# A change to a kernel

A Trainium2 kernel in raw Bass. Each change is traced through the code before it is run; then its result is given, and at the end why.

## The inputs

From the reference program:

~~~python
kernel_name = 'mk_flamingo_gated_d1_seqx_r8_c08eb0'
~~~

The reference program's inputs, by name, type and shape:

~~~text
x: float32 [64, 64, 128]
ctx_512: float32 [64, 64, 64]
g_xattn: float32 [1]
g_ffn: float32 [1]
L0_xattn_Wq: float32 [128, 128]
L0_xattn_bq: float32 [128]
L0_xattn_Wk: float32 [64, 128]
L0_xattn_bk: float32 [128]
L0_xattn_Wv: float32 [64, 128]
L0_xattn_bv: float32 [128]
L0_ffn_Wr: float32 [128, 8]
L0_ffn_br: float32 [8]
L0_ffn_W1: float32 [8, 128, 512]
L0_ffn_W2: float32 [8, 512, 128]
~~~

## The kernel

This version passes the check below. Parts that the changes do not touch are left out, as marked.

~~~python
from contextlib import ExitStack
import concourse.bass as bass
from concourse import mybir
P = 128
F32 = mybir.dt.float32
BF16 = mybir.dt.bfloat16
I32 = mybir.dt.int32
ALU = mybir.AluOpType
ACT = mybir.ActivationFunctionType
AX = mybir.AxisListType
LN_EPS = 1e-5
GT = 4
CREDIT = 2
LEAD = 4
RING = 6
SHIFT, RSTD, SCALE, TOKEN, ROW = 128, 129, 130, 131, 132
def nth(g, last=None):
    if isinstance(g, int):
        g = max(g if last is None else min(g, last), -CREDIT)
    return g + 1 + CREDIT
def attention_moe(nc, x, ctx_in, g_xattn, g_ffn, Wq, bq, Wk, bk, Wv, bv, Wr, br, W1, W2, out):
    B, S, D = x.shape
    KD = ctx_in.shape[2]
    KA = KD + 1
    E, _, F = W1.shape
    N = B * S
    TILES = N // P
    NG = TILES // GT
    FC = F // P
    FFN_TILES = (N + E * (P - 1)) // P
# ... lines 31 to 34 left out
    assert D == P and S == 64 and KD == 64 and GT * P == 512 and NG % 2 == 0 and NG > LEAD and F == 512
    assert (E - 1) * REGION // P < 256
    assert ROW == D + 4 and SPARE < E
    scratch = nc.dram_tensor("scratch", (E * REGION + SPARE * P, ROW), F32, kind="Internal").ap()
# ... lines 39 to 41 left out
    with ExitStack() as stack:
        def sb(name, shape, dt=F32):
            return stack.enter_context(nc.sbuf_tensor(name, shape, dt))
        def sem(name):
            return stack.enter_context(nc.semaphore(name))
        x_all = sb("x_all", [P, TILES * D])
        w1_sb = sb("w1_sb", [P, E * F])
        w2_sb = sb("w2_sb", [P, E * FC * D])
        wq_sb = sb("wq_sb", [P, D])
        wk_sb = sb("wk_sb", [KA, D])
        wv_sb = sb("wv_sb", [KA, D])
        wvg_sb = sb("wvg_sb", [KA, D + 1])
        bq_col = sb("bq_col", [P, 1])
        wr_sb = sb("wr_sb", [P, E])
        br_sb = sb("br_sb", [P, E])
        gates = sb("gates", [P, 2])
        tanh_gates = sb("tanh_gates", [P, 2])
        ident = sb("ident", [P, P])
# ... lines 60 to 66 stand in the diff
        wqT_sb = sb("wqT_sb", [P, D])
        wkT_sb = sb("wkT_sb", [P, KA])
# ... lines 69 to 74 stand in the diff
        stats1 = sb("stats1", [P, TILES, 6])
        stats2 = sb("stats2", [P, GT, 6])
        mv2 = [sb(f"mv2_{i}", [P, GT, 2]) for i in range(2)]
        xn = [sb(f"xn_{i}", [P, GT, D]) for i in range(2)]
        xnT = [sb(f"xnT_{i}", [P, GT * P]) for i in range(2)]
        ctxT = [sb(f"ctxT_{i}", [KA, GT * P]) for i in range(2)]
        qT = [sb(f"qT_{i}", [KA, GT * P]) for i in range(2)]
        rowmax = sb("rowmax", [P, GT])
        shifted = [sb(f"shifted_{i}", [P, GT, S]) for i in range(2)]
        probs = [sb(f"probs_{i}", [P, GT, P]) for i in range(2)]
# ... lines 85 to 96 stand in the diff
        onehot = [sb(f"onehot_{i}", [P, GT, E], BF16) for i in range(2)]
        group_sum = sb("group_sum", [P, E])
        so_far = [sb(f"so_far_{i}", [P, E], BF16) for i in range(2)]
        place_of = sb("place_of", [P, GT, E])
        pad_rows = sb("pad_rows", [P, ROW])
        multiples = sb("multiples", [1, E, TILES])
        tile_no = sb("tile_no", [1, TABLE * TW, E])
        tile_row = sb("tile_row", [1, TABLE * TW])
        ones_e = sb("ones_e", [1, E])
        counts = sb("counts", [1, E])
        pad_at = sb("pad_at", [1, E], I32)
# ... lines 108 to 117 left out
        tok = [sb(f"tok_{i}", [P, ROW]) for i in range(RING)]
        tokn = [sb(f"tokn_{i}", [P, D]) for i in range(2)]
        toknT = [sb(f"toknT_{i}", [P, P]) for i in range(2)]
        w1_now = [sb(f"w1_now_{i}", [P, F]) for i in range(2)]
        hT = [sb(f"hT_{i}", [P, F]) for i in range(2)]
        bank_xT = stack.enter_context(nc.psum_tensor("bank_xT", [P, 512], F32))
        bank_ctx = stack.enter_context(nc.psum_tensor("bank_ctx", [P, 512], F32))
        bank_q = stack.enter_context(nc.psum_tensor("bank_q", [P, 512], F32))
        bank_s = stack.enter_context(nc.psum_tensor("bank_s", [P, 512], F32))
        bank_p = stack.enter_context(nc.psum_tensor("bank_p", [P, 512], F32))
        bank_m = stack.enter_context(nc.psum_tensor("bank_m", [P, 512], F32))
        banks_o = stack.enter_context(nc.psum_tensor("banks_o", [P, 2, 512], F32))
        s_ps = bank_s[:, 0:GT * S].rearrange("p (t k) -> p t k", t=GT)
        lg_ps = bank_ctx[:, 0:GT * E].rearrange("p (t e) -> p t e", t=GT)
        pf_ps = bank_ctx[:, GT * E:2 * GT * E].rearrange("p (t e) -> p t e", t=GT)
# ... lines 133 to 139 stand in the diff
        x_in = [sem("x_in0"), sem("x_in1"), sem("x_in_rest")]
        ctx_in_sem = [sem("ctx_in0"), sem("ctx_in1")]
        attn_w_in, route_w_in, expert_w_in = sem("attn_w_in"), sem("route_w_in"), sem("expert_w_in")
# ... lines 143 to 167 stand in the diff
            sem("table_ready"), sem("pads_written"))
        pads_ready = sem("pads_ready")
        tok_in = [sem(f"tok_in{i}") for i in range(RING)]
        tok_out = [sem(f"tok_out{i}") for i in range(RING)]
        ffn_dve = tokn_ready, toknT_copied, y_added = stages("tokn_ready", "toknT_copied", "y_added")
        ffn_pe = toknT_done, h_done, y_done = stages("toknT_done", "h_done", "y_done")
        gelu_done, w1_copied = sem("gelu_done"), sem("w1_copied")
        def steps(eng, body):
            for k in range(LEAD):
                body(k, k // 2, k % 2)
# ... lines 178 to 185 stand in the diff
        def tiles(eng, body, iteration=None, last=None):
            with eng.Fori(0, LOOPS) as i:
                if iteration:
                    iteration(i)
                for u in range(RING):
                    body(i * RING + u, i, u)
            if last:
                last()
            for j in range(LOOPS * RING, FFN_TILES):
                body(j, LOOPS, j % RING)
        def give_credit(eng, sems):
            for s in sems:
                eng.sem_inc(s, CREDIT)
        def wait_apart(eng, s, count):
            eng.wait_ge(s, count)
            eng.sem_inc(wait_over, 1)
        block = stack.enter_context(nc.Block())
        @block.sync
        def _(sp):
            def load_x(g0, g1, which):
                sp.dma_start(x_all[:, g0 * GT * D:g1 * GT * D].rearrange("p (t d) -> p t d", d=D),
                             x_tok[:, g0 * GT:g1 * GT, :]).then_inc(x_in[which], 16)
            def load_ctx(g, p):
                sp.dma_start(ctx_sb[p][:, :, 0:KD], ctx_tok[:, bass.ds(g * GT, GT), :]).then_inc(ctx_in_sem[p], 16)
            def load_expert(e):
                sp.dma_start(w1_sb[:, bass.ds(e * F, F)], W1.rearrange("e p f -> p e f")[:, bass.ds(e, 1), :]
                             .rearrange("p a f -> p (a f)")).then_inc(expert_w_in, 16)
                sp.dma_start(w2_sb[:, bass.ds(e * F, F)].rearrange("p (c d) -> p c d", d=D),
                             W2.rearrange("e (c p) d -> p (e c) d", p=P)[:, bass.ds(e * FC, FC), :]
# ... lines 215 to 219 left out
            sp.dma_start(wk_sb[KD:KA, :], bk.rearrange("(a d) -> a d", a=1)).then_inc(attn_w_in, 16)
            sp.dma_start(wv_sb[0:KD, :], Wv).then_inc(attn_w_in, 16)
            sp.dma_start(wv_sb[KD:KA, :], bv.rearrange("(a d) -> a d", a=1)).then_inc(attn_w_in, 16)
# ... lines 223 to 226 left out
            load_x(2, NG, 2)
            load_ctx(1, 1)
            sp.dma_start(wr_sb[:], Wr).then_inc(route_w_in, 16)
            sp.dma_start(br_sb[:], br.partition_broadcast(P)).then_inc(route_w_in, 16)
            for e in range(E - NG + 2):
                load_expert(e)
            with sp.Fori(1, NG // 2) as i:
                for u in (0, 1):
                    g = i * 2 + u
                    sp.wait_ge(mix_done, nth(g - 2))
                    load_ctx(g, u)
                    load_expert(g + (E - NG))
            sp.wait_ge(pads_ready, 1)
            sp.dma_start(scratch[E * REGION:E * REGION + SPARE * P, :].rearrange("(t p) c -> p t c", p=P),
                         pad_rows[:].unsqueeze(1).broadcast_to([P, SPARE, ROW])).then_inc(spare_written, 16)
# ... lines 242 to 244 left out
            for e in range(E):
                at = sp.snap(regs[e], min_val=e * REGION, max_val=e * REGION + N)
                sp.dma_start(scratch[bass.ds(at, P), :], pad_rows[:]).then_inc(pads_written, 16)
# ... lines 248 to 252 left out
            def tile_rows(i, n):
                sp.reg_load(at_regs[0:n], tile_at[0:1, bass.ds(i * TW, n)])
                return [sp.snap(r, min_val=0, max_val=E * REGION + (SPARE - 1) * P) for r in at_regs[0:n]]
            def load_tile(at, u):
                sp.dma_start(tok[u][:], scratch[bass.ds(at, P), :]).then_inc(tok_in[u], 16)
# ... lines 258 to 260 left out
                for u, at in enumerate(tile_rows(i, RING)):
                    sp.wait_ge(tok_out[u], i * 16)
                    load_tile(at, u)
            for u, at in enumerate(tile_rows(LOOPS, FFN_TILES - LOOPS * RING)):
                sp.wait_ge(tok_out[u], LOOPS * 16)
                load_tile(at, u)
            for u in range(RING):
                sp.wait_ge(tok_out[u], 16 * (LOOPS + (u < FFN_TILES - LOOPS * RING)))
        @block.gpsimd
        def _(pool):
            give_credit(pool, by_pool)
# ... lines 272 to 311 stand in the diff
                           allow_small_or_imprecise_dtypes=True)
            nc.gpsimd.iota(tile_row[:], [[RING * P, TABLE], [P, TW]], base=0, channel_multiplier=0,
                           allow_small_or_imprecise_dtypes=True)
            nc.gpsimd.iota(region_of[:], [[REGION, E]], base=0, channel_multiplier=0,
                           allow_small_or_imprecise_dtypes=True)
            nc.gpsimd.memset(ones_e[:], 1.0).then_inc(table_consts, 1)
            def norm2(g):
# ... lines 319 to 342 stand in the diff
                if g >= 1:
                    pool.wait_ge(rstd2_ready, nth(g - 1))
                    scatter_rows(g - 1)
            def scatter_tile(j, i, u):
                wait_apart(pool, y_added, nth(j))
                nc.gpsimd.indirect_dma_start(
                    out=out_tok, out_offset=bass.IndirectOffsetOnAxis(ap=tok[u][:, TOKEN:ROW].bitcast(I32), axis=0),
                    in_=tok[u][:, 0:D], in_offset=None, bounds_check=N - 1, oob_is_err=False).then_inc(tok_out[u], 16)
            tiles(pool, scatter_tile)
        @block.scalar
        def _(act):
            give_credit(act, by_act)
            act.sem_inc(gelu_done, CREDIT)
            act.wait_ge(attn_w_in, 16 * 8)
            nc.scalar.activation(tanh_gates[:], gates[:], ACT.Tanh).then_inc(gates_ready, 1)
            def body(k, i, u):
                def evacuate(dst, src, filled, freed, copied, g):
# ... lines 360 to 393 stand in the diff
                    act.wait_ge(qT_done, nth(k))
                    act.wait_ge(scores_done, nth(k - 2))
                    nc.scalar.activation(qT[u][:], bank_q[0:KA, :], ACT.Identity,
                                         bias=bqk_sb[:, 0:1]).then_inc(qT_copied, 1)
            act.wait_ge(folded_copied, 2)
            steps(act, body)
            def gelu(j, i, u):
                act.wait_ge(h_done, nth(j))
                act.wait_ge(y_done, nth(j - 2))
                nc.scalar.activation(hT[u % 2][:], h_ps[u % 2][:], ACT.Gelu).then_inc(gelu_done, 1)
            tiles(act, gelu)
        @block.vector
        def _(dve):
            give_credit(dve, by_dve)
            give_credit(dve, ffn_dve)
            def fold_weights():
                dve.wait_ge(attn_w_in, 16 * 8)
                dve.wait_ge(gates_ready, 1)
                nc.vector.tensor_scalar(wvg_sb[:, 0:D], wv_sb[:], tanh_gates[0:KA, 0:1], None, ALU.mult)
                nc.vector.memset(wvg_sb[0:KD, D:D + 1], 0.0)
                nc.vector.memset(wvg_sb[KD:KA, D:D + 1], 1.0).then_inc(wv_ready, 1)
                dve.wait_ge(wT_ready, 1)
                nc.vector.tensor_copy(wqT_sb[:], wT_ps)
                nc.vector.tensor_copy(wkT_sb[:], wkT_ps).then_inc(wT_copied, 1)
# ... lines 418 to 425 stand in the diff
                for t in range(2 * GT):
                    last = nc.vector.bn_stats(stats1[:, i * 2 * GT + t, :], x_of(i * 2, t))
                last.then_inc(bn1, 1)
                dve.wait_ge(bn1, i + 1)
# ... lines 430 to 445 stand in the diff
                dve.wait_ge(max_done, g + 1)
# ... lines 447 to 472 stand in the diff
                    dve.wait_ge(routing, g * ROUTING + n)
                wide = [P, GT, E]
                dve.wait_ge(exp_ready, nth(g))
                link(nc.vector.tensor_scalar(one_plus[:], exp_neg[:], 1.0, None, ALU.add), 1)
                link(nc.vector.tensor_reduce(least[:], one_plus[:], AX.X, ALU.min), 2)
                link(nc.vector.tensor_tensor(is_max[:], one_plus[:], least[:].broadcast_to(wide), ALU.is_equal), 3)
                link(nc.vector.tensor_tensor(rank_max[:], is_max[:], first_wins[:], ALU.mult), 4)
                link(nc.vector.tensor_reduce(best[:], rank_max[:], AX.X, ALU.max), 5)
                dve.wait_ge(prefix_done, nth(g - 1))
# ... lines 482 to 493 stand in the diff
            def body(k, i, u):
# ... lines 495 to 509 stand in the diff
            dve.wait_ge(consts_ready, 3)
            steps(dve, body)
            table = [0]
            def link(ins):
                table[0] += 1
                ins.then_inc(table_step, 1)
                dve.wait_ge(table_step, table[0])
            deep = [1, TABLE * TW, E]
            dve.wait_ge(table_consts, 1)
            dve.wait_ge(counts_done, 1)
            link(nc.vector.tensor_copy(counts[:], cnt_ps[0:1, :]))
            nc.vector.tensor_tensor(pad_at[:], counts[:], region_of[:], ALU.add).then_inc(pad_at_ready, 1)
            link(nc.vector.tensor_tensor(full[:], counts[:].unsqueeze(2).broadcast_to([1, E, TILES]), multiples[:],
                                         ALU.is_gt))
            link(nc.vector.tensor_reduce(n_tiles[:], full[:], AX.X, ALU.add))
            link(nc.vector.tensor_tensor_scan(end_tile[:], ones_e[:], n_tiles[:], 0.0, ALU.mult, ALU.add))
            link(nc.vector.tensor_tensor(passed[:], end_tile[:].unsqueeze(1).broadcast_to(deep), tile_no[:], ALU.is_le))
            link(nc.vector.tensor_reduce(expert[:], passed[:], AX.X, ALU.add))
            link(nc.vector.tensor_tensor(passed_tiles[:], passed[:], n_tiles[:].unsqueeze(1).broadcast_to(deep), ALU.mult))
            link(nc.vector.tensor_reduce(first_tile[:], passed_tiles[:], AX.X, ALU.add))
            nc.vector.tensor_scalar(weights_at[:], expert[:], float(E - 1), float(F), ALU.min, ALU.mult)
            link(nc.vector.scalar_tensor_tensor(out=row_raw[:], in0=expert[:], scalar=float(REGION), in1=tile_row[:],
                                                op0=ALU.mult, op1=ALU.add))
            nc.vector.scalar_tensor_tensor(out=tile_at[:], in0=first_tile[:], scalar=float(-P), in1=row_raw[:],
                                           op0=ALU.mult, op1=ALU.add).then_inc(table_ready, 1)
            def normalise_tile(j, i, u):
                dve.wait_ge(tok_in[u], i * 16 + 16)
                dve.wait_ge(toknT_done, nth(j - 2))
                nc.vector.tensor_scalar(tokn[u % 2][:], tok[u][:, 0:D], tok[u][:, RSTD:SCALE], tok[u][:, SHIFT:RSTD],
                                        ALU.mult, ALU.add).then_inc(tokn_ready, 1)
            def copy_transposed(j, u):
                dve.wait_ge(toknT_done, nth(j))
                dve.wait_ge(h_done, nth(j - 2))
                nc.vector.tensor_copy(toknT[u % 2][:], tT_ps[u % 2]).then_inc(toknT_copied, 1)
            def copy_w1(u, at):
                nc.vector.tensor_copy(w1_now[u % 2][:], w1_sb[:, bass.ds(at, F)]).then_inc(w1_copied, 1)
            def residual2(j, u):
                dve.wait_ge(y_done, nth(j))
                nc.vector.scalar_tensor_tensor(out=tok[u][:, 0:D], in0=y_ps[u % 2], scalar=tok[u][:, SCALE:TOKEN],
                                               in1=tok[u][:, 0:D], op0=ALU.mult, op1=ALU.add).then_inc(y_added, 1)
            w_regs = [dve.alloc_register(f"wd{m}") for m in range(TW)]
            w_at = []
            def experts_of(i):
                dve.reg_load(w_regs, weights_at[0:1, bass.ds(i * TW, TW)])
# ... lines 554 to 564 left out
            def tile(j, i, u):
                if not isinstance(j, int) or j + 2 < FFN_TILES:
                    copy_transposed(j + 2, u + 2)
                    copy_w1(u + 2, w_at[u + 2])
                if not isinstance(j, int) or j + 3 < FFN_TILES:
                    normalise_tile(j + 3, i + (u + 3) // RING, (u + 3) % RING)
                residual2(j, u)
            tiles(dve, tile, iteration=experts_of, last=lambda: experts_of(LOOPS))
        @block.tensor
        def _(pe):
            give_credit(pe, by_pe)
            give_credit(pe, ffn_pe)
            pe.wait_ge(consts_ready, 1)
            pe.wait_ge(attn_w_in, 16 * 8)
            nc.tensor.transpose(wT_ps, wq_sb[:], ident[:])
            nc.tensor.transpose(wkT_ps, wk_sb[:], ident[0:KA, 0:KA]).then_inc(wT_ready, 1)
# ... lines 581 to 591 stand in the diff
                pe.wait_ge(ctxT_copied, nth(g))
                pe.wait_ge(shifted_ready, nth(g - 1))
                for t in range(GT):
                    for b in range(2):
                        cols = slice(t * P + b * S, t * P + b * S + S)
                        last = nc.tensor.matmul(s_ps[b * S:b * S + S, t, :], qT[p][:, cols], ctxT[p][:, cols],
                                                start=True, stop=True)
                last.then_inc(scores_done, 1)
            def prefix(g, p):
                pe.wait_ge(onehot_ready, nth(g))
                nc.tensor.matmul(pf_ps, before[:], onehot[p][:], start=True, stop=False)
                for t in range(GT - 1):
                    nc.tensor.matmul(pf_ps[:, t + 1:GT, :], ones_b[:],
                                     onehot[p][:, t:t + 1, :].broadcast_to([P, GT - 1 - t, E]),
                                     start=False, stop=False)
                nc.tensor.matmul(pf_ps, ones_b[:], region_part[:], start=False, stop=False)
                nc.tensor.matmul(pf_ps, ones_b[:], so_far[p][:].unsqueeze(1).broadcast_to([P, GT, E]),
# ... lines 609 to 643 stand in the diff
                    last.then_inc(mix_done, 1)
                if live(k, 0):
# ... lines 646 to 664 stand in the diff
            w_regs = [pe.alloc_register(f"w{m}") for m in range(RING)]
            w_at = []
            def experts_of(i):
                pe.reg_load(w_regs, weights_at[0:1, bass.ds(i * TW, RING)])
                w_at[:] = [pe.snap(r, min_val=0, max_val=(E - 1) * F) for r in w_regs]
            def transpose_tile(j, u):
                pe.wait_ge(tokn_ready, nth(j))
                pe.wait_ge(toknT_copied, nth(j - 2))
                nc.tensor.transpose(tT_ps[u % 2], tokn[u % 2][:], ident[:]).then_inc(toknT_done, 1)
            def up(j, u):
                pe.wait_ge(toknT_copied, nth(j))
                pe.wait_ge(w1_copied, j + 1)
                pe.wait_ge(gelu_done, nth(j - 2))
                for c in range(FC):
                    last = nc.tensor.matmul(h_ps[u % 2][:, c * P:(c + 1) * P], w1_now[u % 2][:, c * P:(c + 1) * P],
                                            toknT[u % 2][:], start=True, stop=True)
                last.then_inc(h_done, 1)
            def down(j, u, at):
                pe.wait_ge(gelu_done, nth(j))
                pe.wait_ge(y_added, nth(j - 2))
                for c in range(FC):
                    last = nc.tensor.matmul(y_ps[u % 2], hT[u % 2][:, c * P:(c + 1) * P],
                                            w2_sb[:, bass.ds(at + c * D, D)], start=(c == 0), stop=(c == FC - 1))
                last.then_inc(y_done, 1)
# ... lines 689 to 694 left out
            def tile(j, i, u):
                if not isinstance(j, int) or j + 2 < FFN_TILES:
                    transpose_tile(j + 2, u)
                if not isinstance(j, int) or j + 1 < FFN_TILES:
                    up(j + 1, u + 1)
                down(j, u, w_at[u])
            tiles(pe, tile, iteration=experts_of, last=lambda: experts_of(LOOPS))
# ... lines 702 to 719 left out
~~~

## The check

Each version is built for the chip and then run in the instruction-level simulator with its race detector on. The run must end, and the outputs must be finite and agree with the reference within bounds. A version can fail by a data race, a semaphore race, a deadlock, NaN or inf, wrong values, a read of memory that it has not written, or a refusal by the build. The simulator fills memory that was never written with NaN and refuses most reads of bytes that still belong to an earlier tile.

## Change 1, to the kernel above

~~~diff
--- before.py
+++ after.py
@@ -60,7 +60,7 @@
         before = sb("before", [P, P], BF16)
         ones_b = sb("ones_b", [P, P], BF16)
         minus_half = sb("minus_half", [P, 2 * GT])
-        first_row = sb("first_row", [P, P])
+        averaging = sb("averaging", [P, P])
         region_part = sb("region_part", [P, GT, E], BF16)
         region_of = sb("region_of", [1, E])
         first_wins = sb("first_wins", [P, GT, E])
@@ -69,6 +69,7 @@
         mv1 = sb("mv1", [P, TILES, 2])
         rows = sb("rows", [P, TILES, ROW])
         row_at = sb("row_at", [P, TILES], I32)
+        wr_centred = sb("wr_centred", [P, E])
         wqk_sb = sb("wqk_sb", [P, KA])
         bqk_sb = sb("bqk_sb", [KA, 1])
         ctx_sb = [sb(f"ctx_{i}", [P, GT, KA]) for i in range(2)]
@@ -85,12 +86,13 @@
         probsT = [sb(f"probsT_{i}", [P, GT * P]) for i in range(2)]
         mixT = [sb(f"mixT_{i}", [KA, GT * P]) for i in range(2)]
         inv_sum = sb("inv_sum", [P, 2, GT // 2, 1])
-        x2n = [sb(f"x2n_{i}", [P, GT, D]) for i in range(2)]
-        x2nT = [sb(f"x2nT_{i}", [P, GT * P]) for i in range(2)]
+        x2T = [sb(f"x2T_{i}", [P, GT * P]) for i in range(2)]
+        scaled = sb("scaled", [P, GT, E])
+        logits = sb("logits", [P, GT, E])
         exp_neg = sb("exp_neg", [P, GT, E])
         one_plus = sb("one_plus", [P, GT, E])
         least = sb("least", [P, GT, 1])
-        route_max = [sb(f"route_max_{i}", [P, GT, 1]) for i in range(2)]
+        route_max = sb("route_max", [P, GT, 1])
         is_max = sb("is_max", [P, GT, E])
         rank_max = sb("rank_max", [P, GT, E])
         best = sb("best", [P, GT, 1])
@@ -133,7 +135,7 @@
         cnt_ps = bank_ctx[:, 0:E]
         o_ps = banks_o[:, :, 0:2 * (D + 1)].rearrange("p b (t c) -> p b t c", c=D + 1)
         wT_ps, wkT_ps = bank_p[:, 0:D], bank_p[:, D:D + KA]
-        wqk_ps, bqk_ps = bank_m[:, 0:KA], bank_m[0:KA, KA:KA + 1]
+        wqk_ps, bqk_ps, wr_mean_ps = bank_m[:, 0:KA], bank_m[0:KA, KA:KA + 1], bank_m[:, D:D + E]
         tT_ps = [bank_xT[:, 0:P], bank_ctx[:, 0:P]]
         h_ps = [bank_q, bank_p]
         y_ps = [banks_o[:, 0, 0:D], banks_o[:, 1, 0:D]]
@@ -143,25 +145,27 @@
         zeroed, consts_ready, ids_ready, table_consts = (
             sem("zeroed"), sem("consts_ready"), sem("ids_ready"), sem("table_consts"))
         gates_ready, wv_ready = sem("gates_ready"), sem("wv_ready")
+        wr_mean_done, wr_ready = sem("wr_mean_done"), sem("wr_ready")
         wT_ready, wT_copied, folded, folded_copied = (
             sem("wT_ready"), sem("wT_copied"), sem("folded"), sem("folded_copied"))
         def stages(*names):
             return [sem(n) for n in names]
-        by_dve = xn_ready, shifted_ready, x2_ready, ln2_stats, onehot_ready, placed = stages(
-            "xn_ready", "shifted_ready", "x2_ready", "ln2_stats", "onehot_ready", "placed")
-        by_act = x2n_ready, xnT_copied, ctxT_copied, qT_copied, probs_ready, probsT_copied, mixT_copied, x2nT_copied, \
-            exp_ready = stages("x2n_ready", "xnT_copied", "ctxT_copied", "qT_copied", "probs_ready", "probsT_copied",
-                               "mixT_copied", "x2nT_copied", "exp_ready")
-        by_pe = xnT_done, ctxT_done, qT_done, scores_done, probsT_done, mix_done, attn_done, x2nT_done, \
+        by_dve = shifted_ready, x2_ready, ln2_stats, logits_ready, onehot_ready, placed = stages(
+            "shifted_ready", "x2_ready", "ln2_stats", "logits_ready", "onehot_ready", "placed")
+        by_act = xn_ready, xnT_copied, ctxT_copied, qT_copied, probs_ready, probsT_copied, mixT_copied, x2T_copied, \
+            exp_ready = stages("xn_ready", "xnT_copied", "ctxT_copied", "qT_copied", "probs_ready", "probsT_copied",
+                               "mixT_copied", "x2T_copied", "exp_ready")
+        by_pe = xnT_done, ctxT_done, qT_done, scores_done, probsT_done, mix_done, attn_done, x2T_done, \
             logits_done, prefix_done = stages("xnT_done", "ctxT_done", "qT_done", "scores_done", "probsT_done",
-                                              "mix_done", "attn_done", "x2nT_done", "logits_done", "prefix_done")
-        by_pool = rstd2_ready, scale_ready = stages("rstd2_ready", "scale_ready")
-        ln1_stats, rstd1_ready = sem("ln1_stats"), sem("rstd1_ready")
+                                              "mix_done", "attn_done", "x2T_done", "logits_done", "prefix_done")
+        by_pool = (rstd2_ready,) = stages("rstd2_ready")
+        ln1_stats, norm1_ready = sem("ln1_stats"), sem("norm1_ready")
         scattered = sem("scattered")
-        bn1, bn2, max_done, sums_done, routing = (
-            sem("bn1"), sem("bn2"), sem("max_done"), sem("sums_done"), sem("routing"))
+        bn1, bn2, aggregated, max_done, sums_done, scaled_done, routing, place_done = (
+            sem("bn1"), sem("bn2"), sem("aggregated"), sem("max_done"), sem("sums_done"), sem("scaled_done"),
+            sem("routing"), sem("place_done"))
         ROUTING = 8
-        eps1, eps2, pow2 = sem("eps1"), sem("eps2"), sem("pow2")
+        eps1, pow1, pow2 = sem("eps1"), sem("pow1"), sem("pow2")
         wait_over, spare_written = sem("wait_over"), sem("spare_written")
         counts_done, counts_copied, pad_at_ready, table_step, table_ready, pads_written = (
             sem("counts_done"), sem("counts_copied"), sem("pad_at_ready"), sem("table_step"),
@@ -178,8 +182,12 @@
             with eng.Fori(LEAD // 2, NG // 2) as i:
                 for u in (0, 1):
                     body(i * 2 + u, i, u)
-            for k in range(NG, NG + 3):
+            for k in range(NG, NG + 4):
                 body(k, k // 2, k % 2)
+        def x_of(g, t):
+            return x_all[:, bass.ds(g * (GT * D) + t * D, D)]
+        def x2_of(g, t):
+            return rows[:].rearrange("p t c -> p (t c)")[:, bass.ds(g * (GT * ROW) + t * ROW, D)]
         def live(k, lag):
             return not isinstance(k, int) or 0 <= k - lag < NG
         LOOPS = FFN_TILES // RING
@@ -272,40 +280,41 @@
             nc.gpsimd.memset(ident[:], 0.0).then_inc(zeroed, 1)
             nc.gpsimd.memset(minus_half[:], -0.5)
             nc.gpsimd.memset(before[:], 0.0)
-            nc.gpsimd.memset(first_row[:], 0.0).then_inc(zeroed, 1)
+            nc.gpsimd.memset(averaging[:], 1.0 / D).then_inc(zeroed, 1)
             pool.wait_ge(zeroed, 1)
             nc.gpsimd.affine_select(out=ident[:], in_=ident[:], compare_op=ALU.not_equal, fill=1.0, base=0,
                                     pattern=[[-1, P]], channel_multiplier=1)
             nc.gpsimd.memset(ctx_sb[0][:, :, KD:KA], 1.0)
             nc.gpsimd.memset(ctx_sb[1][:, :, KD:KA], 1.0).then_inc(consts_ready, 1)
-            def rstd1(i):
-                var = mv1[:, i * 2 * GT:(i + 1) * 2 * GT, 1:2]
+            def norm1(i):
+                mean, var = (mv1[:, i * 2 * GT:(i + 1) * 2 * GT, c:c + 1] for c in (0, 1))
                 pool.wait_ge(ln1_stats, i + 1)
                 nc.gpsimd.tensor_scalar(var, var, LN_EPS, None, ALU.add).then_inc(eps1, 1)
                 pool.wait_ge(eps1, i + 1)
-                nc.gpsimd.tensor_tensor(var, var, minus_half[:].unsqueeze(2), ALU.pow).then_inc(rstd1_ready, 1)
-            rstd1(0)
+                nc.gpsimd.tensor_tensor(var, var, minus_half[:].unsqueeze(2), ALU.pow).then_inc(pow1, 1)
+                pool.wait_ge(pow1, i + 1)
+                nc.gpsimd.scalar_tensor_tensor(out=mean, in0=mean, scalar=-1.0, in1=var, op0=ALU.mult,
+                                               op1=ALU.mult).then_inc(norm1_ready, 1)
+            norm1(0)
             nc.gpsimd.memset(probs[0][:], 0.0)
             nc.gpsimd.memset(probs[1][:], 0.0).then_inc(consts_ready, 1)
-            rstd1(1)
+            norm1(1)
             pool.wait_ge(zeroed, 2)
             nc.gpsimd.affine_select(out=before[:], in_=before[:], compare_op=ALU.is_ge, fill=1.0, base=0,
                                     pattern=[[-1, P]], channel_multiplier=1)
-            nc.gpsimd.affine_select(out=first_row[:], in_=first_row[:], compare_op=ALU.not_equal, fill=1.0, base=0,
-                                    pattern=[[0, P]], channel_multiplier=1)
             nc.gpsimd.memset(ones_b[:], 1.0)
             nc.gpsimd.memset(so_far[0][:], 0.0)
             nc.gpsimd.iota(region_part[:], [[0, GT], [REGION // P, E]], base=0, channel_multiplier=0,
                            allow_small_or_imprecise_dtypes=True)
             nc.gpsimd.iota(first_wins[:], [[0, GT], [-1, E]], base=E, channel_multiplier=0,
                            allow_small_or_imprecise_dtypes=True).then_inc(consts_ready, 1)
-            rstd1(2)
+            norm1(2)
             nc.gpsimd.iota(rows[:, :, TOKEN:ROW].bitcast(I32), [[P, TILES]], base=0, channel_multiplier=1
                            ).then_inc(ids_ready, 1)
             nc.gpsimd.memset(pad_rows[:, 0:TOKEN], 0.0)
             nc.gpsimd.iota(pad_rows[:, TOKEN:ROW].bitcast(I32), [[0, 1]], base=N,
                            channel_multiplier=0).then_inc(pads_ready, 1)
-            rstd1(3)
+            norm1(3)
             nc.gpsimd.iota(multiples[:], [[0, E], [P, TILES]], base=0, channel_multiplier=0,
                            allow_small_or_imprecise_dtypes=True)
             nc.gpsimd.iota(tile_no[:], [[RING, TABLE], [1, TW], [0, E]], base=0, channel_multiplier=0,
@@ -319,24 +328,17 @@
                 mean, var = mv2[g % 2][:, :, 0:1], mv2[g % 2][:, :, 1:2]
                 rstd = rows[:, g * GT:(g + 1) * GT, RSTD:SCALE]
                 pool.wait_ge(ln2_stats, nth(g))
-                nc.gpsimd.tensor_scalar(var, var, LN_EPS, None, ALU.add).then_inc(eps2, 1)
-                nc.gpsimd.tensor_scalar(mean, mean, -1.0, None, ALU.mult)
-                pool.wait_ge(eps2, g + 1)
                 nc.gpsimd.tensor_tensor(rstd, var, minus_half[:, 0:GT].unsqueeze(2), ALU.pow).then_inc(pow2, 1)
                 pool.wait_ge(pow2, g + 1)
-                nc.gpsimd.tensor_tensor(rows[:, g * GT:(g + 1) * GT, SHIFT:RSTD], mean, rstd,
-                                        ALU.mult).then_inc(rstd2_ready, 1)
+                nc.gpsimd.scalar_tensor_tensor(out=rows[:, g * GT:(g + 1) * GT, SHIFT:RSTD], in0=mean, scalar=-1.0,
+                                               in1=rstd, op0=ALU.mult, op1=ALU.mult).then_inc(rstd2_ready, 1)
             def scatter_rows(g):
                 pool.wait_ge(placed, nth(g))
-                nc.gpsimd.tensor_scalar(rows[:, g * GT:(g + 1) * GT, SCALE:TOKEN], route_max[g % 2][:],
-                                        tanh_gates[:, 1:2], None, ALU.mult).then_inc(scale_ready, 1)
-                pool.wait_ge(scale_ready, nth(g))
                 for t in range(g * GT, (g + 1) * GT):
                     nc.gpsimd.indirect_dma_start(
                         out=scratch, out_offset=bass.IndirectOffsetOnAxis(ap=row_at[:, t:t + 1], axis=0),
                         in_=rows[:, t, :], in_offset=None).then_inc(scattered, 16)
             pool.wait_ge(ids_ready, 1)
-            pool.wait_ge(gates_ready, 1)
             for g in range(NG + 1):
                 if g < NG:
                     norm2(g)
@@ -360,34 +362,35 @@
                     act.wait_ge(filled, nth(g))
                     act.wait_ge(freed, nth(g - 2))
                     nc.scalar.copy(dst, src).then_inc(copied, 1)
+                def normalise1(g, p):
+                    act.wait_ge(norm1_ready, g // 2 + 1 if isinstance(g, int) else NG // 2)
+                    act.wait_ge(xnT_done, nth(g - 2))
+                    mv_flat = mv1[:].rearrange("p t c -> p (t c)")
+                    for t in range(GT):
+                        def stat(c):
+                            return mv_flat[:, bass.ds(g * (GT * 2) + (t * 2 + c), 1)]
+                        last = nc.scalar.activation(xn[p][:, t, :], x_of(g, t), ACT.Identity, bias=stat(0),
+                                                    scale=stat(1))
+                    last.then_inc(xn_ready, 1)
                 v = 1 - u
                 if live(k, 3):
-                    act.wait_ge(rstd2_ready, nth(k - 3))
-                    act.wait_ge(x2nT_done, nth(k - 5))
-                    for t in range(GT):
-                        def row(a, b):
-                            return rows[:].rearrange("p t c -> p (t c)")[
-                                :, bass.ds((k - 3) * (GT * ROW) + (t * ROW + a), b - a)]
-                        last = nc.scalar.activation(x2n[v][:, t, :], row(0, D), ACT.Identity,
-                                                    bias=row(SHIFT, RSTD), scale=row(RSTD, SCALE))
-                    last.then_inc(x2n_ready, 1)
+                    evacuate(x2T[v][:], bank_m[:], x2T_done, logits_done, x2T_copied, k - 3)
                 if live(k, 1):
                     act.wait_ge(shifted_ready, nth(k - 1))
                     act.wait_ge(probsT_done, nth(k - 3))
                     nc.scalar.activation(probs[v][0:S, :, 0:S], shifted[v][0:S], ACT.Exp)
                     nc.scalar.activation(probs[v][S:P, :, S:P], shifted[v][S:P], ACT.Exp).then_inc(probs_ready, 1)
                 if live(k, 0):
-                    evacuate(ctxT[u][:], bank_ctx[0:KA, :], ctxT_done, scores_done, ctxT_copied, k)
-                if live(k, 3):
-                    evacuate(x2nT[v][:], bank_xT[:], x2nT_done, logits_done, x2nT_copied, k - 3)
+                    normalise1(k, u)
                 if live(k, 1):
                     evacuate(probsT[v][:], bank_p[:], probsT_done, mix_done, probsT_copied, k - 1)
+                if live(k, 3):
+                    act.wait_ge(logits_ready, nth(k - 3))
+                    act.wait_ge(onehot_ready, nth(k - 4))
+                    nc.scalar.activation(exp_neg[:], logits[:], ACT.Exp, scale=-1.0).then_inc(exp_ready, 1)
                 if live(k, 0):
                     evacuate(xnT[u][:], bank_xT[:], xnT_done, qT_done, xnT_copied, k)
-                if live(k, 3):
-                    act.wait_ge(logits_done, nth(k - 3))
-                    act.wait_ge(onehot_ready, nth(k - 4))
-                    nc.scalar.activation(exp_neg[:], lg_ps, ACT.Exp, scale=-1.0).then_inc(exp_ready, 1)
+                    evacuate(ctxT[u][:], bank_ctx[0:KA, :], ctxT_done, scores_done, ctxT_copied, k)
                 if live(k, 1):
                     evacuate(mixT[v][:], bank_m[0:KA, :], mix_done, attn_done, mixT_copied, k - 1)
                 if live(k, 0):
@@ -418,8 +421,9 @@
                 dve.wait_ge(folded, 1)
                 nc.vector.tensor_copy(wqk_sb[:], wqk_ps).then_inc(folded_copied, 1)
                 nc.vector.tensor_copy(bqk_sb[:], bqk_ps).then_inc(folded_copied, 1)
-            def x_of(g, t):
-                return x_all[:, bass.ds(g * (GT * D) + t * D, D)]
+                dve.wait_ge(route_w_in, 32)
+                dve.wait_ge(wr_mean_done, 1)
+                nc.vector.tensor_tensor(wr_centred[:], wr_sb[:], wr_mean_ps, ALU.subtract).then_inc(wr_ready, 1)
             def layer_stats1(i):
                 for a in (0, 1) if i == 0 else (2,):
                     dve.wait_ge(x_in[a], 16)
@@ -430,16 +434,6 @@
                 for t in range(2 * GT):
                     last = nc.vector.bn_aggr(mv1[:, i * 2 * GT + t, :], stats1[:, i * 2 * GT + t, :])
                 last.then_inc(ln1_stats, 1)
-            def normalise1(g, p):
-                dve.wait_ge(rstd1_ready, g // 2 + 1 if isinstance(g, int) else NG // 2)
-                dve.wait_ge(xnT_done, nth(g - 2))
-                mv_flat = mv1[:].rearrange("p t c -> p (t c)")
-                for t in range(GT):
-                    def stat(c):
-                        return mv_flat[:, bass.ds(g * (GT * 2) + (t * 2 + c), 1)]
-                    last = nc.vector.tensor_scalar(xn[p][:, t, :], x_of(g, t), stat(0), stat(1),
-                                                   ALU.subtract, ALU.mult)
-                last.then_inc(xn_ready, 1)
             def softmax_shift(g, p):
                 dve.wait_ge(scores_done, nth(g))
                 nc.vector.tensor_reduce(rowmax[:], s_ps, AX.X, ALU.max).then_inc(max_done, 1)
@@ -447,26 +441,40 @@
                 dve.wait_ge(probs_ready, nth(g - 2))
                 nc.vector.tensor_tensor(shifted[p][:], s_ps, rowmax[:].unsqueeze(2).broadcast_to([P, GT, S]),
                                         ALU.subtract).then_inc(shifted_ready, 1)
-            def residual1(g, p):
-                def x2_of(t):
-                    return rows[:].rearrange("p t c -> p (t c)")[:, bass.ds(g * (GT * ROW) + t * ROW, D)]
+            def residual1(g):
                 dve.wait_ge(attn_done, nth(g))
                 nc.vector.reciprocal(inv_sum[:], o_ps[:, :, :, D:D + 1]).then_inc(sums_done, 1)
                 dve.wait_ge(sums_done, g + 1)
                 for t in range(GT):
                     last = nc.vector.scalar_tensor_tensor(
-                        out=x2_of(t), in0=o_ps[:, t // 2, t % 2, 0:D],
+                        out=x2_of(g, t), in0=o_ps[:, t // 2, t % 2, 0:D],
                         scalar=inv_sum[:, t // 2, t % 2, :], in1=x_of(g, t), op0=ALU.mult, op1=ALU.add)
                 last.then_inc(x2_ready, 1)
+            def layer_stats2(g, p):
                 wait_apart(dve, x2_ready, nth(g))
                 for t in range(GT):
-                    last = nc.vector.bn_stats(stats2[:, t, :], x2_of(t))
+                    last = nc.vector.bn_stats(stats2[:, t, :], x2_of(g, t))
                 last.then_inc(bn2, 1)
                 wait_apart(dve, bn2, g + 1)
                 wait_apart(dve, rstd2_ready, nth(g - 2))
                 for t in range(GT):
                     last = nc.vector.bn_aggr(mv2[p][:, t, :], stats2[:, t, :])
-                last.then_inc(ln2_stats, 1)
+                last.then_inc(aggregated, 1)
+                dve.wait_ge(aggregated, g + 1)
+                nc.vector.tensor_scalar(mv2[p][:, :, 1:2], mv2[p][:, :, 1:2], LN_EPS, None, ALU.add
+                                        ).then_inc(ln2_stats, 1)
+            def column(g, c):
+                return rows[:, bass.ds(g * GT, GT), c:c + 1]
+            def route_logits(g):
+                wide = [P, GT, E]
+                dve.wait_ge(logits_done, nth(g))
+                dve.wait_ge(rstd2_ready, nth(g))
+                nc.vector.tensor_tensor(scaled[:], lg_ps, column(g, RSTD).broadcast_to(wide), ALU.mult
+                                        ).then_inc(scaled_done, 1)
+                dve.wait_ge(scaled_done, g + 1)
+                dve.wait_ge(exp_ready, nth(g - 1))
+                nc.vector.tensor_tensor(logits[:], scaled[:], br_sb[:].unsqueeze(1).broadcast_to(wide), ALU.add
+                                        ).then_inc(logits_ready, 1)
             def choose(g, p):
                 def link(ins, n):
                     ins.then_inc(routing, 1)
@@ -482,12 +490,13 @@
                 link(nc.vector.tensor_tensor(onehot[p][:], rank_max[:], best[:].broadcast_to(wide), ALU.is_equal), 6)
                 link(nc.vector.tensor_reduce(group_sum[:], onehot[p][:].rearrange("p t e -> p e t"), AX.X, ALU.add), 7)
                 nc.vector.tensor_tensor(so_far[1 - p][:], so_far[p][:], group_sum[:], ALU.add).then_inc(onehot_ready, 1)
-                dve.wait_ge(scale_ready, nth(g - 2))
-                nc.vector.reciprocal(route_max[p][:], least[:])
+                nc.vector.reciprocal(route_max[:], least[:]).then_inc(routing, 1)
+                dve.wait_ge(routing, g * ROUTING + 8)
+                nc.vector.tensor_scalar(column(g, SCALE), route_max[:], tanh_gates[:, 1:2], None, ALU.mult)
             def place_rows(g, p):
                 dve.wait_ge(prefix_done, nth(g))
-                nc.vector.tensor_tensor(place_of[:], pf_ps, onehot[p][:], ALU.mult).then_inc(routing, 1)
-                dve.wait_ge(routing, g * ROUTING + 8)
+                nc.vector.tensor_tensor(place_of[:], pf_ps, onehot[p][:], ALU.mult).then_inc(place_done, 1)
+                dve.wait_ge(place_done, g + 1)
                 with nc.allow_low_precision(reason="whole numbers below 2**24 are exact"):
                     nc.vector.tensor_reduce(row_at[:, bass.ds(g * GT, GT)], place_of[:], AX.X, ALU.add
                                             ).then_inc(placed, 1)
@@ -495,15 +504,18 @@
                 v = 1 - u
                 if live(k, 1):
                     softmax_shift(k - 1, v)
-                if live(k, 0):
-                    normalise1(k, u)
+                if live(k, 4):
+                    place_rows(k - 4, u)
                 if isinstance(k, int) and k + 2 < NG // 2:
                     layer_stats1(k + 2)
                 if live(k, 2):
-                    residual1(k - 2, u)
+                    residual1(k - 2)
+                if live(k, 3):
+                    route_logits(k - 3)
+                if live(k, 2):
+                    layer_stats2(k - 2, u)
                 if live(k, 3):
                     choose(k - 3, v)
-                    place_rows(k - 3, v)
             layer_stats1(0)
             layer_stats1(1)
             fold_weights()
@@ -581,11 +593,14 @@
             pe.wait_ge(wT_copied, 1)
             nc.tensor.matmul(wqk_ps, wqT_sb[:], wkT_sb[:], start=True, stop=True)
             nc.tensor.matmul(bqk_ps, wkT_sb[:], bq_col[:], start=True, stop=True).then_inc(folded, 1)
+            pe.wait_ge(route_w_in, 32)
+            pe.wait_ge(zeroed, 2)
+            nc.tensor.matmul(wr_mean_ps, averaging[:], wr_sb[:], start=True, stop=True).then_inc(wr_mean_done, 1)
             pe.wait_ge(folded_copied, 2)
             pe.wait_ge(wv_ready, 1)
             def transposes(dst, src, done):
                 for t in range(GT):
-                    last = nc.tensor.transpose(dst[:, t * P:(t + 1) * P], src[:, t, :], ident[:])
+                    last = nc.tensor.transpose(dst[:, t * P:(t + 1) * P], src[t], ident[:])
                 last.then_inc(done, 1)
             def scores(g, p):
                 pe.wait_ge(qT_copied, nth(g))
@@ -609,35 +624,41 @@
                                  start=False, stop=True).then_inc(prefix_done, 1)
             def body(k, i, u):
                 v = 1 - u
-                if live(k, 0):
-                    pe.wait_ge(ctx_in_sem[u], i * 16 + 16)
-                    pe.wait_ge(placed, nth(k - 4))
-                    transposes(bank_ctx[0:KA, :], ctx_sb[u], ctxT_done)
                 if live(k, 3):
-                    pe.wait_ge(x2n_ready, nth(k - 3))
-                    pe.wait_ge(xnT_copied, nth(k - 1, NG - 1))
-                    transposes(bank_xT, x2n[v], x2nT_done)
+                    pe.wait_ge(x2_ready, nth(k - 3))
+                    pe.wait_ge(mixT_copied, nth(k - 2, NG - 1))
+                    transposes(bank_m, [x2_of(k - 3, t) for t in range(GT)], x2T_done)
+                if live(k, 2):
+                    pe.wait_ge(mixT_copied, nth(k - 2))
+                    pe.wait_ge(x2_ready, nth(k - 3))
+                    for t in range(GT):
+                        last = nc.tensor.matmul(o_ps[:, t // 2, t % 2, :], mixT[u][:, t * P:(t + 1) * P], wvg_sb[:],
+                                                start=True, stop=True)
+                    last.then_inc(attn_done, 1)
+                if live(k, 4):
+                    prefix(k - 4, u)
                 if live(k, 1):
                     pe.wait_ge(probs_ready, nth(k - 1))
                     pe.wait_ge(probsT_copied, nth(k - 2))
-                    transposes(bank_p, probs[v], probsT_done)
+                    transposes(bank_p, [probs[v][:, t, :] for t in range(GT)], probsT_done)
+                if live(k, 3):
+                    pe.wait_ge(x2T_copied, nth(k - 3))
+                    pe.wait_ge(placed, nth(k - 4))
+                    pe.wait_ge(ctxT_copied, nth(k - 1, NG - 1))
+                    for t in range(GT):
+                        last = nc.tensor.matmul(lg_ps[:, t, :], x2T[v][:, t * P:(t + 1) * P], wr_centred[:],
+                                                start=(t == 0), stop=(t == GT - 1))
+                    last.then_inc(logits_done, 1)
                 if live(k, 0):
                     pe.wait_ge(xn_ready, nth(k))
-                    pe.wait_ge(x2nT_copied, nth(k - 3))
-                    transposes(bank_xT, xn[u], xnT_done)
-                if live(k, 3):
-                    pe.wait_ge(x2nT_copied, nth(k - 3))
-                    pe.wait_ge(placed, nth(k - 4))
-                    pe.wait_ge(ctxT_copied, nth(k, NG - 1))
-                    nc.tensor.matmul(lg_ps, first_row[:], br_sb[:].unsqueeze(1).broadcast_to([P, GT, E]),
-                                     start=True, stop=False)
-                    for t in range(GT):
-                        last = nc.tensor.matmul(lg_ps[:, t, :], x2nT[v][:, t * P:(t + 1) * P], wr_sb[:],
-                                                start=False, stop=(t == GT - 1))
-                    last.then_inc(logits_done, 1)
+                    pe.wait_ge(xnT_copied, nth(k - 1))
+                    transposes(bank_xT, [xn[u][:, t, :] for t in range(GT)], xnT_done)
+                    pe.wait_ge(ctx_in_sem[u], i * 16 + 16)
+                    pe.wait_ge(logits_ready, nth(k - 3))
+                    transposes(bank_ctx[0:KA, :], [ctx_sb[u][:, t, :] for t in range(GT)], ctxT_done)
                 if live(k, 1):
                     pe.wait_ge(probsT_copied, nth(k - 1))
-                    pe.wait_ge(mixT_copied, nth(k - 2))
+                    pe.wait_ge(x2T_copied, nth(k - 3, NG - 1))
                     for t in range(GT):
                         last = nc.tensor.matmul(bank_m[0:KA, t * P:(t + 1) * P], ctx_sb[v][:, t, :],
                                                 probsT[v][:, t * P:(t + 1) * P], start=True, stop=True)
@@ -646,19 +667,9 @@
                     pe.wait_ge(xnT_copied, nth(k))
                     pe.wait_ge(qT_copied, nth(k - 1))
                     nc.tensor.matmul(bank_q[0:KA, :], wqk_sb[:], xnT[u][:], start=True, stop=True).then_inc(qT_done, 1)
-                if live(k, 1):
-                    pe.wait_ge(mixT_copied, nth(k - 1))
-                    pe.wait_ge(x2_ready, nth(k - 2))
-                    for t in range(GT):
-                        last = nc.tensor.matmul(o_ps[:, t // 2, t % 2, :], mixT[v][:, t * P:(t + 1) * P], wvg_sb[:],
-                                                start=True, stop=True)
-                    last.then_inc(attn_done, 1)
-                if live(k, 0):
                     scores(k, u)
-                if live(k, 3):
-                    prefix(k - 3, v)
             pe.wait_ge(consts_ready, 3)
-            pe.wait_ge(route_w_in, 32)
+            pe.wait_ge(wr_ready, 1)
             steps(pe, body)
             pe.wait_ge(placed, nth(NG - 1))
             nc.tensor.matmul(cnt_ps, ones_b[:], so_far[NG % 2][:], start=True, stop=True).then_inc(counts_done, 1)
~~~

### Trace

1. Hunks in diff order.
 - `first_row` becomes `averaging` [P,P]. `wr_centred` is new.
 - `x2n`/`x2nT` become `x2T`. `scaled` and `logits` are new, and `route_max` becomes a single buffer.
 - `wr_mean_ps = bank_m[:, D:D + E]` is added beside `wqk_ps` and `bqk_ps` in `bank_m`.
 - Semaphores are regrouped: `xn_ready` moves to ACT, `logits_ready` is added, `scale_ready` goes, and `pow1`, `aggregated`, `scaled_done`, `place_done`, `wr_mean_done` and `wr_ready` are added.
 - `steps` ends at NG+4.
 - Pool: `norm1` also forms -mean*rstd, `norm2` is shortened, and `scatter_rows` loses the scale write.
 - ACT: `normalise1` arrives, the x2T copy reads `bank_m`, and Exp reads `logits`.
 - DVE: `wr_centred` in the fold; `residual1` and `layer_stats2` split; `route_logits`; the SCALE column; `place_rows` at lag 4.
 - PE: mean matmul in the preamble, reordered body, attention output at lag 2, prefix at lag 4.

2. Arithmetic. `averaging` holds 1/D and D == P, so `averaging.T @ wr_sb` puts each column mean of Wr on every partition. Then x2·(Wr − mean) equals (x2 − mean(x2))·Wr, and multiplying by rstd and adding br restores the old logits. For norm 1, `bias=stat(0)` is now -mean*rstd and `scale=stat(1)` is rstd, which matches ACT's func(scale*in+bias). Values agree.

3. Logit accumulation bits. The old bias matmul started the group over all of `lg_ps`; now `start=(t == 0)` covers only t=0. The Trainium skill's PSUM page says a first matmul clears the written-bits of the whole bank over its quadrants, and a later one overwrites where the bit is clear. Columns of t=1..3 are distinct, so each is overwritten. Prefix(k-4) is complete and read by then: `pe.wait_ge(placed, nth(k - 4))`. Sound.

4. Steady use of `bank_m`. Body k: x2T(k-3) waits `mixT_copied, nth(k - 2)`; mix(k-1) waits `x2T_copied, nth(k - 3, NG - 1)`. At k=3 this is mixT(1), then x2T(0), then mix(2). At k=NG+2, x2T(NG-1) waits on the clamped NG-1. ACT is finished before each PE write.

5. Steady use of `bank_ctx`. Prefix(k-4) writes after `onehot_ready(k-4)`, which follows the DVE reads of `lg_ps`. Context group k-1 was copied, because `scores(k-1)` waited for `ctxT_copied`. Context transposes of k wait `logits_ready(k-3)`, and `placed(k-4)` came earlier in the same body. For k=0..2 the credits satisfy these waits. Closed.

6. Is there a cycle in body k? PE x2T(k-3) and attn(k-2) need ACT body k-1. Prefix(k-4) needs the `choose` at the end of DVE body k-1. ACT Exp(k-1) needs scores(k-1), then PE probsT follows. Logits(k-3) need `x2T_copied` and `placed(k-4)`, both early in their bodies. DVE `route_logits(k-3)` also needs `rstd2_ready(k-3)`; Pool reaches that norm2 after `scatter_rows(k-5)`, whose `placed` came a body earlier. PE then takes xn, context, mix, q and scores, and ACT's copies have that same order. No cycle.

7. Lag and counts. k=4..7 in the loop (four `norm1` calls give NG=8) make lag 4 address groups 0..3; k=8..11 finish group 7 at k=11, the last of `range(NG, NG + 4)`. `choose` increments `routing` seven times plus the reciprocal, 8 per group, matching `g * ROUTING + 8`. `place_done` and `scaled_done` count one per group.

8. Removed waits. Pool's `gates_ready` went along with its use of `tanh_gates`; DVE now uses it after `dve.wait_ge(gates_ready, 1)` in the fold. The SCALE write carries no increment, yet `placed` comes from a later DVE instruction, and the skill's PSUM page calls VectorE a strict FIFO. The group's row scatter waits on `placed`. `logits` is rewritten only after `exp_ready(g-1)`, and `mv2[p]` only after `rstd2_ready(g-2)`.

9. The preamble on `bank_m`. PE writes `wqk_ps` (columns 0..64) and `bqk_ps` (column 65), the latter with `.then_inc(folded, 1)`. DVE does `dve.wait_ge(folded, 1)`, then `tensor_copy(wqk_sb[:], wqk_ps)` and `tensor_copy(bqk_sb[:], bqk_ps)`. PE meanwhile goes on: `pe.wait_ge(route_w_in, 32)`, `pe.wait_ge(zeroed, 2)`, then `matmul(wr_mean_ps, ...)` into columns 128 up of that same `bank_m`, all partitions. Bytes are disjoint, bank and quadrants are not.

10. Does anything order that matmul after the two copies? `route_w_in` comes from DMAs that SP issues after its earlier loads; no SP line printed before them waits on DVE. `zeroed` comes from two Pool memsets at its start. The wait that would order it, `pe.wait_ge(folded_copied, 2)`, stands after the matmul. On the other side, DVE waits `wr_mean_done` only after both copies. So the DVE reads and the PE write are unordered.

11. Is that a fault with disjoint columns? The skill's PSUM page says a TensorE write and a VectorE read in one bank and quadrant collide even at different addresses, with wrong read data. The route weights may in fact arrive late, so a run could happen to separate them, but that is timing rather than an ordering. The lines left out of SP's queue could matter only by a wait on DVE, direct or through another engine, and none is visible.

12. After that, `wr_ready` orders the DVE read of `wr_mean_ps` before PE enters `steps`, so later uses of the bank are clean.

13. Weighing. Values, lags, counts and steady-state banks close. What remains is the preamble pair: `wr_mean_ps` written while `wqk_ps`/`bqk_ps` may be read from the same bank. It comes before the main loop and is unordered on every schedule, whether or not the accesses overlap in time. The forecast is a data race of the PSUM bank kind; the remaining doubt is whether the detector orders by bank or by bytes.

Verdict before the run: it fails with a data race (chance of passing: 22 in 100).

### Result

The version was refused by the build.

~~~text
ValueError: I-356: Engine Pool is invalid for TensorScalarPtr instruction. Must be DVE. A scalar_tensor_tensor runs only on the Vector engine (DVE), and the compiler refuses the program. Use nc.vector.scalar_tensor_tensor
  line 728, in kernel: attention_moe(nc, *args)
  line 277, in attention_moe: @block.gpsimd
  line 298, in _: norm1(0)
  line 296, in norm1: nc.gpsimd.scalar_tensor_tensor(out=mean, in0=mean, scalar=-1.0, in1=var, op0=ALU.mult,
~~~

## Trying a fix

The message refuses `nc.gpsimd.scalar_tensor_tensor` in `norm1`, reached at `norm1(0)`: that instruction runs only on the Vector engine. The change folded the negation and product into it; `norm2` makes the same slip. A repair can form -mean*rstd with instructions Pool already ran here. Negating the mean before `pow`, then multiplying after the `pow1` or `pow2` wait, restores the former `norm2` pattern; moving the work to DVE would alter its queue.

The build stopped before the separate fault of steps 9 to 11 could show. `folded` releases DVE's reads of `wqk_ps` and `bqk_ps`, while PE may write `wr_mean_ps` into the same `bank_m`. Their bytes differ, but bank and quadrants coincide. Waiting `folded_copied` at 2 before that matmul orders both copies first.

~~~diff
--- before.py
+++ after.py
@@ -291,9 +291,9 @@
                 pool.wait_ge(ln1_stats, i + 1)
                 nc.gpsimd.tensor_scalar(var, var, LN_EPS, None, ALU.add).then_inc(eps1, 1)
+                nc.gpsimd.tensor_scalar(mean, mean, -1.0, None, ALU.mult)
                 pool.wait_ge(eps1, i + 1)
                 nc.gpsimd.tensor_tensor(var, var, minus_half[:].unsqueeze(2), ALU.pow).then_inc(pow1, 1)
                 pool.wait_ge(pow1, i + 1)
-                nc.gpsimd.scalar_tensor_tensor(out=mean, in0=mean, scalar=-1.0, in1=var, op0=ALU.mult,
-                                               op1=ALU.mult).then_inc(norm1_ready, 1)
+                nc.gpsimd.tensor_tensor(mean, mean, var, ALU.mult).then_inc(norm1_ready, 1)
             norm1(0)
             nc.gpsimd.memset(probs[0][:], 0.0)
@@ -329,8 +329,9 @@
                 rstd = rows[:, g * GT:(g + 1) * GT, RSTD:SCALE]
                 pool.wait_ge(ln2_stats, nth(g))
+                nc.gpsimd.tensor_scalar(mean, mean, -1.0, None, ALU.mult)
                 nc.gpsimd.tensor_tensor(rstd, var, minus_half[:, 0:GT].unsqueeze(2), ALU.pow).then_inc(pow2, 1)
                 pool.wait_ge(pow2, g + 1)
-                nc.gpsimd.scalar_tensor_tensor(out=rows[:, g * GT:(g + 1) * GT, SHIFT:RSTD], in0=mean, scalar=-1.0,
-                                               in1=rstd, op0=ALU.mult, op1=ALU.mult).then_inc(rstd2_ready, 1)
+                nc.gpsimd.tensor_tensor(rows[:, g * GT:(g + 1) * GT, SHIFT:RSTD], mean, rstd,
+                                        ALU.mult).then_inc(rstd2_ready, 1)
             def scatter_rows(g):
                 pool.wait_ge(placed, nth(g))
@@ -596,6 +597,6 @@
             pe.wait_ge(route_w_in, 32)
             pe.wait_ge(zeroed, 2)
+            pe.wait_ge(folded_copied, 2)
             nc.tensor.matmul(wr_mean_ps, averaging[:], wr_sb[:], start=True, stop=True).then_inc(wr_mean_done, 1)
-            pe.wait_ge(folded_copied, 2)
             pe.wait_ge(wv_ready, 1)
             def transposes(dst, src, done):
~~~

Both unsupported calls give way to Pool operations that the earlier kernel used, with unchanged semaphore counts. The negation precedes `pow`, whose counted completion precedes the product. DVE raises `folded_copied` twice before it waits `wr_mean_done`, so the moved wait brings no cycle. The remaining risk is a fault in the reordered main loop, which the refused build never reached: a race, a deadlock or a value outside the bounds. Chance of passing: 71 in 100.

The patched version was refused by the build.

~~~text
AssertionError: a register-held lhsT / LDWEIGHTS address is not supported with float32 operands
  line 674, in _: steps(pe, body)
  line 184, in steps: body(i * 2 + u, i, u)
  line 631, in body: transposes(bank_m, [x2_of(k - 3, t) for t in range(GT)], x2T_done)
  line 604, in transposes: last = nc.tensor.transpose(dst[:, t * P:(t + 1) * P], src[t], ident[:])
~~~

### A second try, on top of the first

The Pool refusal is gone: the build now stops at PE's x2 transposes, a fault that the refusal hid; the `bank_m` order is still untested. The message forbids a register-held stationary address with float32 operands. Inside `Fori`, `k` lives in a register, and `x2_of(k - 3, t)` slices `rows` by it. A transpose takes that input as stationary; formerly `x2n[v]` had a fixed address. The change's `transposes(bank_m, [x2_of(k - 3, t) ...` set this off.

A repair must supply x2 at a fixed address. `residual1` can write `x2_now`, and `layer_stats2`, which already waits `x2_ready`, can copy it to `rows`. One buffer suffices: PE issues x2T(k-3) before attention k-2, whose `attn_done` admits the next `residual1`. Other printed PE stationary operands use fixed addresses.

~~~diff
--- before.py
+++ after.py
@@ -88,4 +88,5 @@
         inv_sum = sb("inv_sum", [P, 2, GT // 2, 1])
         x2T = [sb(f"x2T_{i}", [P, GT * P]) for i in range(2)]
+        x2_now = sb("x2_now", [P, GT, D])
         scaled = sb("scaled", [P, GT, E])
         logits = sb("logits", [P, GT, E])
@@ -449,5 +450,5 @@
                 for t in range(GT):
                     last = nc.vector.scalar_tensor_tensor(
-                        out=x2_of(g, t), in0=o_ps[:, t // 2, t % 2, 0:D],
+                        out=x2_now[:, t, :], in0=o_ps[:, t // 2, t % 2, 0:D],
                         scalar=inv_sum[:, t // 2, t % 2, :], in1=x_of(g, t), op0=ALU.mult, op1=ALU.add)
                 last.then_inc(x2_ready, 1)
@@ -455,5 +456,6 @@
                 wait_apart(dve, x2_ready, nth(g))
                 for t in range(GT):
-                    last = nc.vector.bn_stats(stats2[:, t, :], x2_of(g, t))
+                    nc.vector.tensor_copy(x2_of(g, t), x2_now[:, t, :])
+                    last = nc.vector.bn_stats(stats2[:, t, :], x2_now[:, t, :])
                 last.then_inc(bn2, 1)
                 wait_apart(dve, bn2, g + 1)
@@ -629,5 +631,5 @@
                     pe.wait_ge(x2_ready, nth(k - 3))
                     pe.wait_ge(mixT_copied, nth(k - 2, NG - 1))
-                    transposes(bank_m, [x2_of(k - 3, t) for t in range(GT)], x2T_done)
+                    transposes(bank_m, [x2_now[:, t, :] for t in range(GT)], x2T_done)
                 if live(k, 2):
                     pe.wait_ge(mixT_copied, nth(k - 2))
~~~

The stationary address is now fixed, and no wait or count changes. `x2_now` takes 2 KiB per partition, while the change removed 4 KiB of `x2n`. The copy into `rows` precedes the group's `placed` in DVE's queue, and the scatter waits on `placed`. The reuse of one buffer rests on PE's order up to `attn_done`. The reordered loop has still never run, so a race or deadlock there is the main risk. Chance of passing: 72 in 100.

The patched version passed the check.

The pass confirms that the Pool products and the fixed-address x2 transposes build, and that the patched program satisfies the check; it was not run on a chip. The patch cures both refusals for the check. It gives up the two fused products and transposing straight from `rows`, and adds four DVE copies per group. The moved `folded_copied` wait orders both copies before the `wr_mean_ps` matmul; no run tested it alone, so no run shows that the check needs it.

## Why change 1 failed

Two build rules decide the case, each stated by a build message: a `scalar_tensor_tensor` belongs to the Vector engine, and a float32 stationary operand of PE cannot take its address from a register. The kernel before the change kept both: on these lines Pool had only `tensor_scalar` and `tensor_tensor`, and PE transposed `x2n[v]`, a buffer that ACT had filled from the register-addressed row. Dropping that buffer removed the fixed address.

On a chip. The build refuses this version, so no program exists and nothing reaches a chip.

The trace in hindsight. Step 2 checked the algebra of the new product and never asked whether Pool has the instruction. Step 1's "`norm1` also forms -mean*rstd, `norm2` is shortened" hid the opcode, and step 8 looked only at waits. The diff adds `nc.gpsimd.scalar_tensor_tensor` twice, while every other printed one is on `nc.vector`: that was the cue.

Step 1 also passed over the second refusal with "`x2n`/`x2nT` become `x2T`". Steps 4 and 6 followed the waits of x2T(k-3), not its operand's address. The cue was `bass.ds(g * (GT * ROW) + t * ROW, D)` in `x2_of`, used on PE with the loop's `k`.

Step 13 was therefore wrong that only the `bank_m` pair remained, and the verdict named a data race where the build refused the version. The order that steps 9 to 11 found missing was never run without the moved wait, so no run shows whether the detector would report it.

To carry over. When a change moves or fuses work, check first that each new instruction exists on its engine and that its operands may be addressed so: `scalar_tensor_tensor` is refused on Pool, and a float32 stationary operand of PE needs an address that no register holds.
